# A change to a kernel

A Trainium2 kernel in raw Bass. Each change is traced through the code before it is run; then its result is given, and at the end why.

## The inputs

From the reference program:

~~~python
kernel_name = 'mk_decoder_preln_d2_seqx_r4_78df49'
~~~

The reference program's inputs, by name, type and shape:

~~~text
x: float32 [8, 256, 512]
ctx_2048: float32 [8, 256, 512]
mask_BxS2_ik0: int32 [8, 256]
L0_attn_w_qkv: float32 [1536, 512]
L0_attn_w_out: float32 [512, 512]
L0_attn_w_c1: float32 [128, 512]
L0_attn_w_c2: float32 [1, 128]
L0_xattn_Wq: float32 [512, 512]
L0_xattn_bq: float32 [512]
L0_xattn_Wk: float32 [512, 512]
L0_xattn_bk: float32 [512]
L0_xattn_Wv: float32 [512, 512]
L0_xattn_bv: float32 [512]
L0_xattn_Wo: float32 [512, 512]
L0_xattn_bo: float32 [512]
L0_xattn_ln_gamma: float32 [512]
L0_xattn_ln_beta: float32 [512]
L0_xattn_residual_scale: float32 []
L0_ffn_gate_weight: float32 [64, 512]
L0_ffn_Wg: float32 [64, 352, 512]
L0_ffn_Wu: float32 [64, 352, 512]
L0_ffn_Wd: float32 [64, 512, 352]
L0_ffn_Sg: float32 [704, 512]
L0_ffn_Su: float32 [704, 512]
L0_ffn_Sd: float32 [512, 704]
L1_attn_in_proj_w: float32 [1284, 512]
L1_attn_conv_w: float32 [768, 4]
L1_attn_conv_b: float32 [768]
L1_attn_dt_bias: float32 [4]
L1_attn_A_log: float32 [4]
L1_attn_D: float32 [4]
L1_attn_norm_w: float32 [512]
L1_attn_out_proj_w: float32 [512, 512]
L1_xattn_gamma: float32 []
L1_ffn_Wr: float32 [512, 8]
L1_ffn_br: float32 [8]
L1_ffn_W1: float32 [512, 2048]
L1_ffn_b1: float32 [2048]
L1_ffn_W2: float32 [2048, 512]
L1_ffn_b2: float32 [512]
L1_ffn_A1: float32 [8, 16, 512]
L1_ffn_B1: float32 [8, 2048, 16]
L1_ffn_A2: float32 [8, 16, 2048]
L1_ffn_B2: float32 [8, 512, 16]
~~~

## The kernel

This version passes the check below. Parts that the changes do not touch are left out, as marked.

~~~python
from contextlib import ExitStack
import numpy as np
import concourse.bass as bass
from concourse import mybir
ALU = mybir.AluOpType
ACT = mybir.ActivationFunctionType
AX = mybir.AxisListType
F32 = mybir.dt.float32
U32 = mybir.dt.uint32
I32 = mybir.dt.int32
F32R = mybir.dt.float32r
BF16 = mybir.dt.bfloat16
P = 128
NSEQ, S, D = 8, 256, 512
T = NSEQ * S
NT = S // P
KC = D // P
# ... lines 18 to 22 left out
QK_SCALE = float(np.float32(HD ** -0.5))
# ... lines 24 to 29 left out
E, M, TOPK = 64, 352, 6
NG, TG = 8, 3
EPG = E // NG
CAP = 192
# ... lines 34 to 36 left out
C_TILES = [(0, P), (P, CAP - P)]
SMALL = CAP - P
PRODUCTS = ((0, 0), (0, 1), (1, 0))
# ... lines 40 to 99 left out
def layernorm_stats(dve, sy, src, st, mv, before=None):
# ... lines 101 to 105 left out
def layernorm_apply(dve, sy, k, src, dst, mv, rstd):
    for j in range(NT):
        dve.wait_ge(sy["rstd_ready"], NT * k + j + 1)
        dve.tensor_scalar(dst[:, j, :], src[:, j, :], mv[:, j, 0:1], rstd[:, j:j + 1],
                          ALU.subtract, ALU.mult).then_inc(sy["normed_ready"], 1)
def layernorm_rows(dve, sy, k, src, dst, st, mv, rstd, before=None):
# ... lines 112 to 120 left out
    for kc in range(KC):
        ins = pe.transpose(bank[:, kc * P:(kc + 1) * P], src[:, j, kc * P:(kc + 1) * P], ident)
    return ins
def project_pe(pe, out, lhs_of, rhs_of, chunks=KC):
    for kc in range(chunks):
        ins = pe.matmul(out, lhs_of(kc), rhs_of(kc), start=(kc == 0), stop=(kc == chunks - 1))
# ... lines 127 to 136 left out
def shared_weights(nc, ctx):
    shapes = {"w_gate": [P, KC, E], "w_sg": [P, KC, MS], "w_su": [P, KC, MS], "w_sd": [P, len(MS_CHUNKS), D],
              "hr0": [P, NT, D]}
    return {n: ctx.enter_context(nc.sbuf_tensor(n, shape, F32)) for n, shape in shapes.items()}
def phase1(nc, sy, const, dr, held, nseq=NSEQ):
    with ExitStack() as ctx:
        def sb(name, shape, dt=F32):
            return ctx.enter_context(nc.sbuf_tensor(name, shape, dt))
# ... lines 145 to 154 left out
        hi = sb("hi", [P, NT])
# ... lines 156 to 159 left out
        hT2 = [sb(f"hT_{part}", [P, KC, S], F32R) for part in ("hi", "lo")]
# ... lines 161 to 178 left out
        ident, bank, bank_pair = const["ident"], const["bank"], const["bank_pair"]
# ... lines 180 to 343 left out
        def _(act):
            def split_hi(u, n):
# ... lines 346 to 352 left out
                act.activation(w_slot[u % 2][:, n, 0, :], raw_piece(u, n), ACT.Copy).then_inc(sy["w_hi"], 1)
            def cols_copy(at):
                for j in range(NT):
                    act.wait_ge(sy["rowsT_psum"], at + j + 1)
# ... lines 357 to 364 left out
            def values_copy(i, j):
                act.wait_ge(sy["v_psum"], due("v_psum", i, j + 1))
                act.activation(v[:, j, :], bank(6 + j)[:, :], ACT.Copy).then_inc(sy["v_ready"], 1)
# ... lines 368 to 377 left out
            for i in range(nseq):
                for c in range(2 * KC):
                    act.wait_ge(sy["qk_proj"], due("qk_proj", i, c + 1))
                    act.activation(qk_raw[:, c, :], bank(2 + c % 2)[:, 0:S], ACT.Copy,
                                   scale=-QK_SCALE if c < KC else 1.0).then_inc(sy["qk_raw_ready"], 1)
# ... lines 383 to 385 left out
                for n in range(LPAIRS):
# ... lines 387 to 390 left out
                    for k in range(2):
                        scores = bank_pair(2 * (n % 2))[:, k, :]
                        act.activation(probs[:, n % 3, k, 0:P], scores[:, 0:P], ACT.Exp, bias=smin[:, n, 0, k:k + 1],
                                       scale=-1.0, accum_out=ssum[:, c, 0, r + k:r + k + 1])
# ... lines 395 to 429 left out
        def _(pe):
            def rows_to_cols(src, normed, at):
                for j in range(NT):
                    pe.wait_ge(sy["normed_ready"], normed + j + 1)
                    transposes_pe(pe, ident, src, turned_bank(at, j), j).then_inc(sy["rowsT_psum"], 1)
# ... lines 435 to 479 left out
            def values(i, j):
# ... lines 481 to 483 left out
                products(bank(6 + j)[:, :], lambda p, kc: hT2[p][:, kc, j * P:(j + 1) * P],
                         lambda p, kc: w_slot[0][:, kc, p, :], PRODUCTS).then_inc(sy["v_psum"], 1)
            def scores(i, n):
# ... lines 487 to 493 left out
                for q0, k0, at, width in ((0, 0, 0, P), (P, WINDOW, P, BAND)):
                    for k in range(2):
                        rows = slice((2 * (n % 2) + k) * HD, (2 * (n % 2) + k + 1) * HD)
                        ins = pe.matmul(bank_pair(2 * (n % 2))[:, k, at:at + width], qk[rows, c, q0:q0 + P],
                                        qk[rows, KC + c, k0:k0 + width], start=False, stop=True,
                                        skip_group_check=True)
# ... lines 500 to 542 left out
            def cross_heads(i, c):
                pe.wait_ge(sy["xprobs_ready"], due("xprobs_ready", i, 2 * c + 2))
                for kt in range(NT):
                    for r in range(HPC):
                        hh = c * HPC + r
                        pe.matmul(bank(4 + c // 2)[r * HD:(r + 1) * HD, (c % 2) * S:(c % 2 + 1) * S],
                                  xv[:, kt, hh * HD:(hh + 1) * HD], xprobs[:, (hh // 2) % 4, kt, hh % 2, :],
                                  start=(kt == 0), stop=(kt == NT - 1), tile_position=(0, r * HD),
                                  skip_group_check=True)
                for kt in range(NT):
                    for r in range(HPC):
                        hh = c * HPC + r
                        ins = pe.matmul(bank(6)[r * HD:(r + 1) * HD, 0:S], one_hot[:, c, :],
                                        xprobs[:, (hh // 2) % 4, kt, hh % 2, :], start=(c == 0 and kt == 0),
                                        stop=(c == KC - 1 and kt == NT - 1), tile_position=(0, r * HD),
                                        skip_group_check=True)
# ... lines 559 to 629 left out
        def _(dve):
# ... lines 631 to 674 left out
            def split_lo(u, n):
                dve.wait_ge(sy["w_hi"], split_done(u, n))
                dve.tensor_tensor(w_slot[u % 2][:, n, 1, :], raw_piece(u, n), w_slot[u % 2][:, n, 0, :].bitcast(F32),
                                  ALU.subtract).then_inc(sy["w_lo"], 1)
            def cols_lo(at):
                for j in range(NT):
                    cols = slice(j * P, (j + 1) * P)
                    dve.wait_ge(sy["colsT_ready"], at + j + 1)
                    dve.tensor_tensor(hT2[1][:, :, cols], turned_bank(at, j)[:, :].rearrange("p (c t) -> p c t", c=KC),
                                      hT2[0][:, :, cols].bitcast(F32), ALU.subtract).then_inc(sy["colsT_lo"], 1)
# ... lines 685 to 772 left out
def shared_expert(nc, sy, const, dr, held, nseq=NSEQ):
    with ExitStack() as ctx:
        def sb(name, shape, dt=F32):
            return ctx.enter_context(nc.sbuf_tensor(name, shape, dt))
        def parts(name, shape):
            return [sb(f"{name}_{part}", shape, F32R) for part in ("hi", "lo")]
        NM = len(MS_CHUNKS)
# ... lines 780 to 788 left out
        th = sb("sth", [P, 2, S])
# ... lines 790 to 812 left out
        ident, bank = const["ident"], const["bank"]
# ... lines 814 to 860 left out
        def _(pool):
            def rows_lo(s, j):
                pool.wait_ge(sy["hThi_ready"], NT * s + j + 1)
                cols = slice(j * P, (j + 1) * P)
                pool.tensor_tensor(hT2[s % 2][1][:, :, cols], h32[s % 2][:, :, cols],
                                   hT2[s % 2][0][:, :, cols].bitcast(F32), ALU.subtract).then_inc(sy["hTlo_ready"], 1)
# ... lines 867 to 885 left out
            for n, (m, w) in enumerate(MS_CHUNKS):
                pool.wait_ge(sy["sd_hi"], n + 1)
                pool.tensor_tensor(sd2[1][0:w, n, :], w_sd[0:w, n, :], sd2[0][0:w, n, :].bitcast(F32), ALU.subtract
# ... lines 889 to 906 left out
        def _(act):
            def weights_hi(n):
                m, w = MS_CHUNKS[n]
                for gu in range(2):
                    act.activation(gu2[gu][0][:, :, m:m + w], raw[gu][:, :, m:m + w], ACT.Copy
                                   ).then_inc(sy["gu_hi"], 1)
                act.activation(sd2[0][0:w, n, :], w_sd[0:w, n, :], ACT.Copy).then_inc(sy["sd_hi"], 1)
            def turned(s, j):
                cols = slice(j * P, (j + 1) * P)
                act.wait_ge(sy["rowsT_psum"], NT * s + j + 1)
                act.activation(h32[s % 2][:, :, cols], TURNED, ACT.Copy).then_inc(sy["colsT_ready"], 1)
                act.wait_ge(sy["colsT_ready"], NT * s + j + 1)
                act.activation(hT2[s % 2][0][:, :, cols], h32[s % 2][:, :, cols], ACT.Copy
                               ).then_inc(sy["hThi_ready"], 1)
# ... lines 921 to 925 left out
            def act_hi(g):
                w = MS_CHUNKS[g % NM][1]
                act.wait_ge(sy["act_sh_ready"], g + 1)
                act.activation(a2[0][0:w, g % 3, :], a[0:w, g % 2, :], ACT.Copy).then_inc(sy["ahi_ready"], 1)
            weights_hi(0)
            for j in range(NT):
                turned(0, j)
            weights_hi(1)
            exponentials(0)
            for g in range(CHUNKS):
# ... lines 936 to 944 left out
                act.activation(th[0:w, g % 2, :], bank(2 + g % 2)[0:w, 0:S], ACT.Tanh, scale=0.5
# ... lines 946 to 948 left out
                if n < NT and s + 1 < nseq:
                    turned(s + 1, n)
# ... lines 951 to 953 left out
        def _(pe):
            def turn_rows(s, j):
# ... lines 956 to 959 left out
                transposes_pe(pe, ident, hr[s % 2], bank(1), j).then_inc(sy["rowsT_psum"], 1)
# ... lines 961 to 967 left out
            def counts(s):
                pe.wait_ge(sy["sel_ready"], s + 1)
                pe.matmul(places[:, 0, :], const["tri_lt"], sel[:, 0, :], start=True, stop=True)
                pe.matmul(places[:, 1, :], const["tri_lt"], sel[:, 1, :], start=True, stop=False)
                pe.matmul(places[:, 1, :], const["ones"], sel[:, 0, :], start=False, stop=True)
                pe.matmul(counted, const["ones"], sel[:, 0, :], start=True, stop=False)
                pe.matmul(counted, const["ones"], sel[:, 1, :], start=False, stop=True).then_inc(sy["pos_psum"], 1)
            def turn_last():
                pe.wait_ge(sy["slot_ready"], nseq)
                pe.transpose(last_rows, last_token, ident).then_inc(sy["last_psum"], 1)
            def gate_up(g):
# ... lines 979 to 984 left out
                for gu in range(2):
                    if s == 0:
                        pe.wait_ge(sy["gu_lo"], 2 * n + gu + 1)
                    for i, (wp, xp) in enumerate(PRODUCTS):
                        for kc in range(KC):
                            ins = pe.matmul(bank(2 + g % 2)[0:w, gu * S:(gu + 1) * S], gu2[gu][wp][:, kc, m:m + w],
                                            hT2[s % 2][xp][:, kc, :], start=(i == 0 and kc == 0),
                                            stop=(i == 2 and kc == KC - 1))
                ins.then_inc(sy["gate_psum"], 1)
            def down(g):
# ... lines 995 to 1001 left out
                for j in range(NT):
                    for i, (ap, wp) in enumerate(PRODUCTS):
                        ins = pe.matmul(down_bank(s, j)[:, :], a2[ap][0:w, g % 3, j * P:(j + 1) * P],
                                        sd2[wp][0:w, n, :], start=(n == 0 and i == 0),
# ... lines 1006 to 1028 left out
        def _(dve):
            def ln(ins):
                sy.link(dve, "dve_link", ins)
            def weights_lo(n):
                m, w = MS_CHUNKS[n]
                for gu in range(2):
                    dve.wait_ge(sy["gu_hi"], 2 * n + gu + 1)
                    dve.tensor_tensor(gu2[gu][1][:, :, m:m + w], raw[gu][:, :, m:m + w],
                                      gu2[gu][0][:, :, m:m + w].bitcast(F32), ALU.subtract).then_inc(sy["gu_lo"], 1)
            def gated(g):
# ... lines 1039 to 1043 left out
                ln(dve.scalar_tensor_tensor(out=a[0:w, g % 2, :], in0=th[0:w, g % 2, :], scalar=1.0,
# ... lines 1045 to 1047 left out
            def act_lo(g):
                w = MS_CHUNKS[g % NM][1]
                dve.wait_ge(sy["ahi_ready"], g + 1)
                dve.tensor_tensor(a2[1][0:w, g % 3, :], a[0:w, g % 2, :], a2[0][0:w, g % 3, :].bitcast(F32),
                                  ALU.subtract).then_inc(sy["alo_ready"], 1)
# ... lines 1053 to 1061 left out
            def negmax(s):
                dve.wait_ge(sy["router_psum"], NT * (s + 1))
                ln(dve.tensor_reduce(rm[:], logits, AX.X, ALU.max))
                dve.tensor_scalar(rm[:], rm[:], -1.0, None, ALU.mult).then_inc(sy["negmax_router"], 1)
            def groups(s):
# ... lines 1067 to 1069 left out
                ln(dve.tensor_reduce(gs[:].rearrange("p j g -> p (j g)"),
                                     sc[:].rearrange("p j (g e) -> p (j g) e", g=NG), AX.X, ALU.max))
# ... lines 1072 to 1081 left out
                ln(dve.tensor_reduce(gmask[:], geq[:], AX.X, ALU.add))
# ... lines 1083 to 1086 left out
            def experts(s):
# ... lines 1088 to 1102 left out
                dve.tensor_reduce(sel[:], eeq[:], AX.X, ALU.add).then_inc(sy["sel_ready"], 1)
            def slots_of_experts(s):
# ... lines 1105 to 1110 left out
                ln(dve.tensor_scalar(taken[:], pos[:], float(CAP - 1), float(DROPPED), ALU.is_ge, ALU.mult))
                ln(dve.scalar_tensor_tensor(out=pos[:], in0=pos[:], scalar=float(CAP - 1),
# ... lines 1113 to 1115 left out
            def slots(s):
# ... lines 1117 to 1119 left out
                ln(dve.tensor_reduce(slot_v[:, :, 0:TOPK], junk[:], AX.X, ALU.add))
# ... lines 1121 to 1132 left out
            for g in range(CHUNKS + 1):
# ... lines 1134 to 1158 left out
                if s == nseq - 1 and n == 4:
                    dve.wait_ge(sy["last_psum"], 1)
                    sy.link(dve, "last_link", dve.tensor_reduce(last_c[:], last_rows, AX.X, ALU.max))
                    dve.tensor_copy(last_i[:], last_c[:]).then_inc(sy["last_ready"], 1)
            out(nseq - 1)
            sy.end_turn(dve, 0, 1, "dve_link")
def phase2(nc, sy, const, dr, next_weights):
    with ExitStack() as ctx:
        def sb(name, shape, dt=F32):
            return ctx.enter_context(nc.sbuf_tensor(name, shape, dt))
        def parts(name, shape):
            return [[sb(f"{name}_{part}{b}", shape, F32R) for part in ("hi", "lo")] for b in range(2)]
        NM = len(M_CHUNKS)
        wgu = [sb(f"wgu{b}", [P, 2, KC, M]) for b in range(2)]
        wd = [sb(f"wd{q}", [P, NM, D]) for q in range(4)]
# ... lines 1174 to 1180 stand in the diff
        yo = [sb(f"yo{b}", [P, 2, D]) for b in range(2)]
        ident, bank = const["ident"], const["bank"]
        slot_token, expert_out = dr["slot_token"], dr["expert_out"]
        rows = dr["normed_rows"].rearrange("n s d -> (n s) d")
        tail = M - (NM - 1) * P
        block = ctx.enter_context(nc.Block())
        def quads(eng, step):
            for e in range(4):
                step(e, e // 2, e % 2, e < 2, e)
            with eng.Fori(1, E // 4 - 1) as n4:
                for q in range(4):
                    step(n4 * 4 + q, n4 * 2 + q // 2, q % 2, False, q)
# ... lines 1193 to 1199 stand in the diff
                sp.dma_start(idx[b][:, 0:1], slot_token[bass.ds(e * CAP, P)]).then_inc(sy[f"idx_in{b}"], 16)
                sp.dma_start(idx[b][0:CAP - P, 1:2], slot_token[bass.ds(e * CAP + P, CAP - P)]
                             ).then_inc(sy[f"idx_in{b}"], 16)
            def load_weights(e, b, q):
                sp.dma_start(wgu[b][:], dr["w_gu"][bass.ds(e, 1)].rearrange("o p t c m -> (o p) t c m")
                             ).then_inc(sy[f"ew_in{b}"], 16)
                sp.dma_start(wd[q][:, 0:NM - 1, :], dr["w_d"][bass.ds(e, 1), 0:(NM - 1) * P].rearrange(
                    "o (c p) n -> (o p) c n", p=P)).then_inc(sy[f"ew_in{b}"], 16)
                sp.dma_start(wd[q][0:tail, NM - 1, :], dr["w_d"][bass.ds(e, 1), (NM - 1) * P:M].rearrange(
                    "o p n -> (o p) n")).then_inc(sy[f"ew_in{b}"], 16)
            load_idx(0, 0)
            load_weights(0, 0, 0)
            def step(e, n, b, first, q):
# ... lines 1213 to 1217 left out
                if not first:
                    sp.wait_ge(sy["wgu_lo"], (e - 1) * 2)
                    sy.alone(sp)
                    sp.wait_ge(sy["wd_lo"], e - 1)
# ... lines 1222 to 1225 left out
            for dst, src in next_weights:
                sp.dma_start(dst, src).then_inc(sy["w3_in"], 16)
        @block.gpsimd
        def _(pool):
            def gather(e, n, b, first):
                pool.wait_ge(sy[f"idx_in{b}"], n * 32 + 32)
                sy.alone(pool)
                if not first:
                    pool.wait_ge(sy["exT_psum"], e - 1)
                    sy.alone(pool)
                for t, (c0, w) in enumerate(C_TILES):
                    pool.indirect_dma_start(
# ... lines 1238 to 1254 stand in the diff
                for gu in range(2):
                    act.activation(wgu2[b][0][:, gu], wgu[b][:, gu], ACT.Copy).then_inc(sy["wgu_hi"], 1)
            def hi_down(b, q):
                act.activation(wd2[b][0][:, 0:NM - 1, :], wd[q][:, 0:NM - 1, :], ACT.Copy)
                act.activation(wd2[b][0][0:tail, NM - 1, :], wd[q][0:tail, NM - 1, :], ACT.Copy
                               ).then_inc(sy["wd_hi"], 1)
# ... lines 1261 to 1271 stand in the diff
                    xT_copy(e + 1, 1 - b)
                if more and e is not E - 2:
                    hi_gu(n + 1, b)
                act.wait_ge(sy["edown_psum"], e + 1)
                if not first:
                    act.wait_ge(sy[f"eout{b}"], n * 48)
                act.activation(yo[b][:, 0, :], bank(5)[:, :], ACT.Copy, scale=0.5)
                act.activation(yo[b][:, 1, 0:D // 2], bank(6)[:, 0:D // 2], ACT.Copy, scale=0.5
                               ).then_inc(sy["eout_ready"], 1)
                act.wait_ge(sy["eout_ready"], e + 1)
                act.dma_start(expert_out[bass.ds(e * CAP, P)], yo[b][:, 0, :]).then_inc(sy[f"eout{b}"], 16)
                for half in range(2):
                    act.dma_start(expert_out[bass.ds(e * CAP + P, SMALL), half * (D // 2):(half + 1) * (D // 2)],
# ... lines 1285 to 1287 left out
            for b in range(2):
                for part in range(2):
                    act.activation(wd2[b][part][tail:P, NM - 1, :], wd[b][tail:P, NM - 1, :], ACT.Copy
                                   ).then_inc(sy["epad_ready"], 1)
                    act.activation(aT2[b][part][tail:P, NM - 1, :], act_rows[tail:P, NM - 1, :], ACT.Copy
                                   ).then_inc(sy["epad_ready"], 1)
            hi_down(0, 0)
            xT_copy(0, 0)
            hi_gu(0, 1)
            quads(act, step)
            act.wait_ge(sy["eout0"], 24 * E)
            act.wait_ge(sy["eout1"], 24 * E)
        @block.tensor
        def _(pe):
            def turn_rows(e, b, n, first):
# ... lines 1303 to 1312 stand in the diff
                for m, (m0, w) in enumerate(M_CHUNKS):
# ... lines 1314 to 1328 stand in the diff
                pe.wait_ge(sy["wd_lo"], e + 1)
                if not (first and b == 0):
                    pe.wait_ge(sy["eout_ready"], e)
                for m in range(NM):
                    pe.wait_ge(sy["eact_ready"], e * NM + (m + 1))
                    for i, (ap, wp) in enumerate(PRODUCTS):
                        pe.matmul(bank(5)[:, :], aT2[b][ap][:, m, 0:P], wd2[b][wp][:, m, :],
                                  start=(m == 0 and i == 0), stop=(m == NM - 1 and i == 2))
                for m in range(NM):
                    for half in range(2):
                        ins = pe.matmul(bank(6)[half * SMALL:(half + 1) * SMALL, 0:D // 2], act[:, m, P:CAP],
                                        wd[q][:, m, half * (D // 2):(half + 1) * (D // 2)],
                                        start=(m == 0), stop=(m == NM - 1),
                                        tile_position=(0, half * SMALL), skip_group_check=True)
                ins.then_inc(sy["edown_psum"], 1)
            pe.wait_ge(sy["ezero_ready"], 7)
            pe.wait_ge(sy["epad_ready"], 8)
            turn_rows(0, 0, 0, True)
            quads(pe, step)
        @block.vector
        def _(dve):
            for b in range(2):
                dve.memset(xg[b][CAP - P:P, 1, :], 0.0).then_inc(sy["ezero_ready"], 1)
            for q in range(4):
                dve.memset(wd[q][tail:P, NM - 1, :], 0.0).then_inc(sy["ezero_ready"], 1)
            dve.memset(act[tail:P, NM - 1, :], 0.0).then_inc(sy["ezero_ready"], 1)
            def lo_gu(e, b, gu):
                dve.wait_ge(sy["wgu_hi"], e * 2 + (gu + 1))
                dve.tensor_tensor(wgu2[b][1][:, gu], wgu[b][:, gu], wgu2[b][0][:, gu].bitcast(F32), ALU.subtract
# ... lines 1358 to 1376 stand in the diff
                    for gu in range(2):
                        lo_gu(e + 1, 1 - b, gu)
                if not (first and b == 0):
# ... lines 1380 to 1407 stand in the diff
MH = 4
XBC = D + 2 * P
NXBC = XBC // P
LH = 8
LD = S // LH
HPT = P // LD
LD_SCALE = float(np.float32(1.0) / np.sqrt(np.float32(LD)))
PAIRS = LH * 4 // 2
LE, LR, LK = 8, 16, 2
F = 2048
FC = F // P
SCALING = 2.0
# ... lines 1420 to 1423 left out
def mixers(nc, sy, const, dr, tiles, nseq=NSEQ):
    with ExitStack() as ctx:
        def sb(name, shape, dt=F32):
            return ctx.enter_context(nc.sbuf_tensor(name, shape, dt))
# ... lines 1428 to 1440 left out
        h2 = [[sb(f"h_{part}{b}", [P, NT, D], F32R) for part in ("hi", "lo")] for b in range(2)]
        cx2 = [[sb(f"cx_{part}{b}", [P, NT, D], F32R) for part in ("hi", "lo")] for b in range(2)]
# ... lines 1443 to 1449 left out
        def view(at, *shape):
            n = int(np.prod(shape))
            names = "abcd"[:len(shape)]
            return scratch[:, at:at + n].rearrange(f"p ({' '.join(names)}) -> p {' '.join(names)}",
# ... lines 1454 to 1464 left out
        ident, bank, bank_pair = const["ident"], const["bank"], const["bank_pair"]
# ... lines 1466 to 1531 left out
        def _(pool):
# ... lines 1533 to 1550 left out
            def norm(s, count):
                rstd_pool(pool, sy, count, mv[s % 2], ve[s % 2], rstd[s % 2], const["minus_half"])
            def triangles(k):
# ... lines 1554 to 1557 left out
                for m, (src, t) in enumerate(((tri_gt[:], 0), (tri_gt[:], 1), (tri_le[:, P:2 * P], 1))):
                    at = (b * NT + t) * MH + hd
                    ins = pool.tensor_scalar(trid[b][:, hd, m, :], src, dts[:, 9, at:at + 1], None, ALU.mult)
                ins.then_inc(sy["tri_ready"], 1)
            def context_low(s):
                pool.wait_ge(sy["cx_hi_ready"], s + 1)
                pool.tensor_tensor(cx2[s % 2][1][:], cx[:], cx2[s % 2][0][:].bitcast(F32), ALU.subtract
                                   ).then_inc(sy["cx_lo_ready"], 1)
            def gate_norm(k):
                b, hd = (k // MH) % 2, k % MH
                pool.wait_ge(sy["sumsq_ready"], k + 1)
                sums = by_tile(ssq[b])[:, :, hd]
                sy.link(pool, "pool_link", pool.tensor_scalar(sums, sums, 1.0 / P, EPS, ALU.mult, ALU.add))
                pool.tensor_tensor(by_tile(grstd[b])[:, :, hd], sums, const["minus_half"][:, 0:NT], ALU.pow
# ... lines 1572 to 1576 left out
            for p in range(npair):
                first, second = 2 * p, 2 * p + 1
                more = p + 1 < npair
                for n in range(GATHERS):
                    if more and p:
# ... lines 1582 to 1591 left out
                if more:
# ... lines 1593 to 1603 left out
        def _(act):
            def rows_copy(s):
                b = s % 2
                for j in range(NT):
                    act.wait_ge(sy["rowsT_psum"], 8 * (s // 2) + NT * b + j + 1)
                    act.activation(hT[b][:, :, j * P:(j + 1) * P],
                                   bank(2 * b + j).rearrange("p (c t) -> p c t", c=KC), ACT.Copy
                                   ).then_inc(sy["colsT_ready"], 1)
            def gated_copy(s):
                b = s % 2
                for j in range(NT):
                    act.wait_ge(sy["rowsT_psum"], 8 * (s // 2) + 4 + NT * b + j + 1)
                    act.activation(hT[b][:, :, j * P:(j + 1) * P], bank(j).rearrange("p (c t) -> p c t", c=KC), ACT.Copy
                                   ).then_inc(sy["colsT_ready"], 1)
            def time_steps(at, end, count):
                act.wait_ge(sy["dtabs_ready"], count)
                act.activation(dts[:, 2, at:end], dts[:, 1, at:end], ACT.Exp, scale=-1.0).then_inc(sy["dtexp_ready"], 1)
                act.wait_ge(sy["dtone_ready"], count)
                act.activation(dts[:, 4, at:end], dts[:, 3, at:end], ACT.Ln).then_inc(sy["dtln_ready"], 1)
            def convolved(seqs):
                chunks = [NXBC * s + c for s in seqs for c in range(NXBC)]
                for n in chunks + [chunks[-1] + 1]:
                    if n <= chunks[-1]:
                        b, c = (n // NXBC) % 2, n % NXBC
                        act.wait_ge(sy["xbc_psum"], n + 1)
                        act.activation(convh[b][:, c, :], bank(1 + n % 3)[:, 0:S], ACT.Identity,
                                       bias=conv_b[:, c:c + 1], scale=conv_w[:, c, 3:4])
                        act.activation(raw[b][:, c, :], bank(1 + n % 3)[:, 0:S], ACT.Copy).then_inc(sy["xbc_raw_ready"], 1)
                    if n > chunks[0]:
# ... lines 1633 to 1636 left out
                        act.activation(cth[:, (n - 1) % 2, :], convh[b][:, c, :], ACT.Tanh
                                       ).then_inc(sy["convtanh_ready"], 1)
            def gates(s):
# ... lines 1640 to 1642 left out
                for j in range(NT):
                    act.wait_ge(sy["z_psum"], NT * s + j + 1)
                    act.activation(xz[b][:, j, :], bank(4 + 2 * b + j), ACT.Tanh, scale=0.5
                                   ).then_inc(sy["ztanh_ready"], 1)
            def context_high(s):
                act.wait_ge(sy["cx_in"], 16 * (s + 1))
                act.activation(cx2[s % 2][0][:], cx[:], ACT.Copy).then_inc(sy["cx_hi_ready"], 1)
            def input_rows(s):
                b = s % 2
                act.wait_ge(sy["xrows_psum"], s + 1)
                act.activation(xr[b], bank(4 + b)[:, S:2 * S].rearrange("p (t d) -> p t d", t=NT), ACT.Copy
                               ).then_inc(sy["xrows_ready"], 1)
            def scaled_rows(s):
# ... lines 1656 to 1658 left out
                for t in range(NT):
                    for hd in range(MH):
                        at = (b * NT + t) * MH + hd
                        ins = act.activation(xdt[b][:, t, hd, :], xr[b][:, t, :], ACT.Copy, scale=dts[:, 8, at:at + 1])
# ... lines 1663 to 1675 left out
            def scaled(k):
                b, hd = (k // MH) % 2, k % MH
                act.wait_ge(sy["gated_norm"], k + 1)
                for j in range(NT):
                    head = y[b][:, j, hd * P:(hd + 1) * P]
                    ins = act.activation(head, head, ACT.Copy, scale=grstd[b][:, j * MH + hd:j * MH + hd + 1])
                    if hd == MH - 1:
                        ins.then_inc(sy["attn_ready"], 1)
            def high(s, j):
                act.wait_ge(sy["normed_ready"], NT * norm2(s) + j + 1)
                act.activation(h2[s % 2][0][:, j, :], h[s % 2][:, j, :], ACT.Copy, scale=-LD_SCALE
                               ).then_inc(sy["h_hi_ready"], 1)
            def copy_recips(s, g):
                act.wait_ge(sy["recT_psum"], NT * s + g + 1)
                act.activation(y[s % 2][:, g, :], bank(7 - g), ACT.Copy, scale=gamma).then_inc(sy["rec_ready"], 1)
            def exponentials(q):
# ... lines 1692 to 1696 left out
                for k in range(2):
                    act.activation(prob[:, q % 4, k, :], bank_pair(2 * (q % 2))[:, k, :], ACT.Exp,
                                   bias=smin[b][:, n, k:k + 1], scale=-1.0,
                                   accum_out=ssum[b][:, g, lc, r + k:r + k + 1]).then_inc(sy["sexp_ready"], 1)
            def turned_copy(q):
# ... lines 1702 to 1704 left out
                act.activation(probT[:, (q // 2) % 2, 2 * (q % 2), :], bank(4), ACT.Copy).then_inc(sy["sT_act"], 1)
# ... lines 1706 to 1754 left out
        def _(pe):
            def turn_rows(s):
                b = s % 2
                for j in range(NT):
                    pe.wait_ge(sy["normed_ready"], NT * norm1(s) + j + 1)
                    transposes_pe(pe, ident, h[b], bank(2 * b + j), j).then_inc(sy["rowsT_psum"], 1)
# ... lines 1761 to 1794 left out
            def decays(k):
# ... lines 1796 to 1802 left out
                pe.matmul(dec[:, 0:2 * P], tri[:, hd, 0, :], tri_le[:, 0:2 * P], start=False, stop=True,
                          skip_group_check=True)
                pe.matmul(dec[:, P:2 * P], tri[:, hd, 2, :], tri_le[:, 0:P], start=False, stop=True,
                          skip_group_check=True)
                pe.matmul(dec[:, 2 * P:3 * P], tri[:, hd, 1, :], tri_le[:, 0:P], start=False, stop=True,
                          skip_group_check=True).then_inc(sy["decay_psum"], 1)
# ... lines 1809 to 1937 left out
        def _(dve):
# ... lines 1939 to 1954 left out
            def apply(s, j, src, count):
                b = s % 2
                dve.wait_ge(sy["rstd_ready"], NT * count + j + 1)
                dve.tensor_scalar(h[b][:, j, :], src[:, j, :], mv[b][:, j, 0:1], rstd[b][:, j:j + 1],
                                  ALU.subtract, ALU.mult).then_inc(sy["normed_ready"], 1)
# ... lines 1960 to 2090 left out
            for p in range(npair):
                first, second = 2 * p, 2 * p + 1
                more = p + 1 < npair
# ... lines 2094 to 2165 left out
def lora_ffn(nc, sy, const, dr, norms, nseq=NSEQ):
    with ExitStack() as ctx:
        def sb(name, shape, dt=F32):
            return ctx.enter_context(nc.sbuf_tensor(name, shape, dt))
        def parts(name, shape):
            return [sb(f"{name}_{part}", shape, F32R) for part in ("hi", "lo")]
# ... lines 2172 to 2191 left out
        ident, bank = const["ident"], const["bank"]
# ... lines 2193 to 2265 left out
        def _(act):
# ... lines 2267 to 2275 left out
            def mask_copy(s, j):
                act.wait_ge(sy["f_maskT_psum"], NT * s + j + 1)
                act.activation(maskT[s % 2][:, :, j * P:(j + 1) * P], TURNED, ACT.Copy).then_inc(sy["f_maskT"], 1)
            def m_hi(s):
                act.wait_ge(sy["f_m"], s + 1)
                act.activation(m2[s % 2][0][:], mf[:], ACT.Copy).then_inc(sy["f_m_hi"], 1)
            def up_hi(f):
                act.wait_ge(sy[f"f_up_in{f % RAW}"], 16 * (f // RAW + 1))
                act.activation(up2[0][:, f, :], up_raw[:, f % RAW, :], ACT.Copy).then_inc(sy["f_up_hi"], 1)
# ... lines 2285 to 2295 left out
            def w2_hi(g):
# ... lines 2297 to 2299 left out
                act.activation(w22[0][:, g % LAG, :], w2_raw[:, g % RAW, :], ACT.Copy).then_inc(sy["f_w2_hi"], 1)
            def ca_hi(g):
# ... lines 2302 to 2304 left out
                act.activation(ca2[0][:, g % LAG], act2[:, g % LAG], ACT.Copy).then_inc(sy["f_ca_hi"], 1)
            def mix_hi(g):
# ... lines 2307 to 2309 left out
                act.activation(mix2[0][:, g % LAG, :], mixf[:, g % LAG, :], ACT.Copy).then_inc(sy["f_mix_hi"], 1)
            def t2m_hi(s):
                act.wait_ge(sy["f_t2m"], s + 1)
                act.activation(t2m2[0][:], t2f[:, 0, :], ACT.Copy).then_inc(sy["f_t2m_hi"], 1)
            act.wait_ge(sy["f_fixed_in"], 16 * 4)
            act.activation(fixed2[0][:], fixed_raw, ACT.Copy).then_inc(sy["f_fixed_hi"], 1)
# ... lines 2316 to 2346 left out
        def _(pe):
            def turn_rows(s, j):
# ... lines 2349 to 2353 left out
                transposes_pe(pe, ident, xin, bank(5), j).then_inc(sy["f_hT_psum"], 1)
# ... lines 2355 to 2384 left out
            def lora(g, which, done):
                s, f = g // FC, g % FC
                for i, (wp, mp) in enumerate(PRODUCTS):
                    ins = pe.matmul(hidden(g), b1l_at(wp, f), m2[s % 2][mp][:, which, :], start=False, stop=(i == 2),
                                    skip_group_check=True)
# ... lines 2390 to 2447 left out
        def _(dve):
# ... lines 2449 to 2478 left out
            def masked(s):
# ... lines 2480 to 2482 left out
                dve.tensor_tensor(mf[:, 1, :], mf[:, 1, :], mf[:, 0, :], ALU.subtract).then_inc(sy["f_m"], 1)
# ... lines 2484 to 2487 left out
            def up_lo(f):
                dve.wait_ge(sy["f_up_hi"], f + 1)
                dve.tensor_tensor(up2[1][:, f, :], up_raw[:, f % RAW, :], up2[0][:, f, :].bitcast(F32),
                                  ALU.subtract).then_inc(sy["f_up_lo"], 1)
# ... lines 2492 to 2495 left out
            def w2_lo(g):
                dve.wait_ge(sy["f_w2_hi"], g + 1)
                dve.tensor_tensor(w22[1][:, g % LAG, :], w2_raw[:, g % RAW, :], w22[0][:, g % LAG, :].bitcast(F32),
                                  ALU.subtract).then_inc(sy["f_w2_lo"], 1)
# ... lines 2500 to 2503 left out
            def mix_lo(g):
                dve.wait_ge(sy["f_mix_hi"], g + 1)
                dve.tensor_tensor(mix2[1][:, g % LAG, :], mixf[:, g % LAG, :], mix2[0][:, g % LAG, :].bitcast(F32),
                                  ALU.subtract).then_inc(sy["f_mix_lo"], 1)
# ... lines 2508 to 2572 left out
def constants(nc, sy, ctx):
    ident = ctx.enter_context(nc.sbuf_tensor("ident", [P, P], F32))
    iota_t = ctx.enter_context(nc.sbuf_tensor("iota_row", [P, E], F32))
    minus_half = ctx.enter_context(nc.sbuf_tensor("minus_half", [P, 16], F32))
    psum = ctx.enter_context(nc.psum_tensor("psum", [P, 8, 512], F32))
# ... lines 2578 to 2596 left out
def program(nc, dr, phases=(1, 2, 3), nseq=NSEQ):
    with ExitStack() as ctx:
        sy = Sync(nc, ctx)
        for n in ("turn_done", "turn_go"):
            sy[n]
        const = constants(nc, sy, ctx)
# ... lines 2603 to 2692 left out
~~~

## The check

Each version is built for the chip and then run in the instruction-level simulator with its race detector on. The run must end, and the outputs must be finite and agree with the reference within bounds. A version can fail by a data race, a semaphore race, a deadlock, NaN or inf, wrong values, a read of memory that it has not written, or a refusal by the build. The simulator fills memory that was never written with NaN and refuses most reads of bytes that still belong to an earlier tile. The race detector takes semaphore waits and drains, with what follows from them, as order. Queue order serves between TensorE's matmuls and transposes, except in the row-tile case below; on another engine it does not order a compute instruction's write after an earlier compute instruction's read, whatever the distance. It also counts as data races, when nothing orders them, two engines on one PSUM bank and 32-partition quadrant, reads included; two matmuls from different row tiles of one tiling mode into one bank and quadrant; and two Pool instructions in which different Q7 cores both read or both write the same 16 partitions, the cores being counted from each operand's start partition. A wait on an engine's compute instruction covers its earlier compute instructions. Most reads of SBUF or PSUM bytes last written under another tensor's name are refused, padding included.

## Change 1, to the kernel above

~~~diff
--- before.py
+++ after.py
@@ -1174,7 +1174,8 @@
         wgu2, wd2 = parts("wgu", [P, 2, KC, M]), parts("wd", [P, NM, D])
         idx = [sb(f"idx{b}", [P, 2], I32) for b in range(2)]
         xg = [sb(f"xg{b}", [P, 2, D]) for b in range(2)]
-        xT2 = parts("xT", [P, KC, CAP])
+        xT2 = [sb(f"xT{b}", [P, KC, 2, CAP], F32R) for b in range(2)]
+        esum = [sb(f"esum{gu}", [P, NM - 1, CAP]) for gu in range(2)]
         th, act = sb("eth", [P, NM, CAP]), sb("eact", [P, NM, CAP])
         act_rows = act
         aT2 = parts("aT", [P, NM, CAP])
@@ -1193,7 +1194,10 @@
             for e in range(E - 4, E):
                 step(e, e // 2, e % 2, False, e % 4)
         def turned(t):
-            return bank(t)[:, :].rearrange("p (c t) -> p c t", c=2)[:, :, 0:CAP]
+            at = bank(0)[:, :] if t == 0 else bank(6)[:, D // 2:D]
+            return at.rearrange("p (c t) -> p c t", c=KC)
+        def sums(m, gu):
+            return (bank(1 + 2 * m + gu), 0) if m < NM - 1 else (bank(7), gu * CAP)
         @block.sync
         def _(sp):
             def load_idx(e, b):
@@ -1238,17 +1242,25 @@
                         out=xg[b][0:w, t, :], out_offset=None, in_=rows,
                         in_offset=bass.IndirectOffsetOnAxis(ap=idx[b][0:w, t:t + 1], axis=0)
                     ).then_inc(sy[f"xg_in{b}"], 16)
+            def lo_down(e, b, q):
+                pool.wait_ge(sy["wd_hi"], e + 1)
+                pool.tensor_tensor(wd2[b][1][:, 0:NM - 1, :], wd[q][:, 0:NM - 1, :],
+                                   wd2[b][0][:, 0:NM - 1, :].bitcast(F32), ALU.subtract)
+                pool.tensor_tensor(wd2[b][1][0:tail, NM - 1, :], wd[q][0:tail, NM - 1, :],
+                                   wd2[b][0][0:tail, NM - 1, :].bitcast(F32), ALU.subtract).then_inc(sy["wd_lo"], 1)
             def step(e, n, b, first, q):
                 if e is not E - 1:
                     gather(e + 1, n + b, 1 - b, first and b == 0)
+                    lo_down(e + 1, 1 - b, (q + 1) % 4)
             gather(0, 0, 0, True)
+            lo_down(0, 0, 0)
             quads(pool, step)
         @block.scalar
         def _(act):
             def xT_copy(e, b):
                 act.wait_ge(sy["exT_psum"], e + 1)
-                for t in range(2):
-                    ins = act.activation(xT2[b][0][:, 2 * t:2 * t + 2, :], turned(t), ACT.Copy)
+                for t, (c0, w) in enumerate(C_TILES):
+                    ins = act.activation(xT2[b][:, :, 0, c0:c0 + w], turned(t), ACT.Copy)
                 ins.then_inc(sy["exT_hi"], 1)
             def hi_gu(n, b):
                 act.wait_ge(sy[f"ew_in{b}"], n * 48 + 48)
@@ -1261,11 +1273,15 @@
             def step(e, n, b, first, q):
                 more = e is not E - 1
                 for m, (m0, w) in enumerate(M_CHUNKS):
-                    act.wait_ge(sy["egu_psum"], e * NM + (m + 1))
+                    if m < NM - 1:
+                        act.wait_ge(sy["egsum_ready"], e * (NM - 1) + (m + 1))
+                        gate = esum[0][0:w, m, :]
+                    else:
+                        act.wait_ge(sy["egu_psum"], e * NM + (m + 1))
+                        gate = sums(m, 0)[0][0:w, 0:CAP]
                     if not (first and b == 0):
                         act.wait_ge(sy["egate_ready"], e * NM + (m + 1 - NM))
-                    act.activation(th[0:w, m, :], bank(2 + m)[0:w, 0:CAP], ACT.Tanh, scale=0.5
-                                   ).then_inc(sy["etanh_ready"], 1)
+                    act.activation(th[0:w, m, :], gate, ACT.Tanh, scale=0.5).then_inc(sy["etanh_ready"], 1)
                     if more and m == 0:
                         hi_down(1 - b, (q + 1) % 4)
                 if more:
@@ -1303,10 +1319,9 @@
                 pe.wait_ge(sy[f"xg_in{b}"], n * 32 + 32)
                 if not first:
                     pe.wait_ge(sy["exT_lo"], e)
-                for kc in range(KC):
-                    for t in range(2):
-                        at = (kc % 2) * 2 * P + t * P
-                        ins = pe.transpose(bank(kc // 2)[:, at:at + P], xg[b][:, t, kc * P:(kc + 1) * P], ident)
+                for t, (c0, w) in enumerate(C_TILES):
+                    for kc in range(KC):
+                        ins = pe.transpose(turned(t)[:, kc, :], xg[b][0:w, t, kc * P:(kc + 1) * P], ident[0:w, 0:w])
                 ins.then_inc(sy["exT_psum"], 1)
             def step(e, n, b, first, q):
                 pe.wait_ge(sy["exT_lo"], e + 1)
@@ -1314,15 +1329,26 @@
                     if not (first and b == 0):
                         pe.wait_ge(sy["eact_ready"], e * NM + (m + 1 - NM))
                     for gu in range(2):
-                        for i, (wp, xp) in enumerate(PRODUCTS):
-                            if m == 0 and i == 0:
-                                pe.wait_ge(sy["wgu_hi"], e * 2 + (gu + 1))
-                            if m == 0 and wp:
+                        to, at = sums(m, gu)
+                        if m == 0:
+                            pe.wait_ge(sy["wgu_hi"], e * 2 + (gu + 1))
+                        if m < NM - 1:
+                            for kc in range(KC):
+                                pe.matmul(to[0:w, 0:2 * CAP], wgu2[b][0][:, gu, kc, m0:m0 + w],
+                                          xT2[b][:, kc, :, :].rearrange("p i t -> p (i t)"),
+                                          start=(kc == 0), stop=False, skip_group_check=True)
+                            if m == 0:
                                 pe.wait_ge(sy["wgu_lo"], e * 2 + (gu + 1))
                             for kc in range(KC):
-                                ins = pe.matmul(bank(2 + m)[0:w, gu * CAP:(gu + 1) * CAP],
-                                                wgu2[b][wp][:, gu, kc, m0:m0 + w], xT2[b][xp][:, kc, :],
-                                                start=(i == 0 and kc == 0), stop=(i == 2 and kc == KC - 1))
+                                ins = pe.matmul(to[0:w, 0:CAP], wgu2[b][1][:, gu, kc, m0:m0 + w],
+                                                xT2[b][:, kc, 0, :], start=False, stop=(kc == KC - 1),
+                                                skip_group_check=True)
+                        else:
+                            for i, (wp, xp) in enumerate(PRODUCTS):
+                                for kc in range(KC):
+                                    ins = pe.matmul(to[0:w, at:at + CAP], wgu2[b][wp][:, gu, kc, m0:m0 + w],
+                                                    xT2[b][:, kc, xp, :], start=(i == 0 and kc == 0),
+                                                    stop=(i == 2 and kc == KC - 1))
                     ins.then_inc(sy["egu_psum"], 1)
                 if e is not E - 1:
                     turn_rows(e + 1, 1 - b, n + b, False)
@@ -1358,19 +1384,10 @@
                                   ).then_inc(sy["wgu_lo"], 1)
             def xT_lo(e, b):
                 dve.wait_ge(sy["exT_hi"], e + 1)
-                for t in range(2):
-                    ins = dve.tensor_tensor(xT2[b][1][:, 2 * t:2 * t + 2, :], turned(t),
-                                            xT2[b][0][:, 2 * t:2 * t + 2, :].bitcast(F32), ALU.subtract)
+                for t, (c0, w) in enumerate(C_TILES):
+                    ins = dve.tensor_tensor(xT2[b][:, :, 1, c0:c0 + w], turned(t),
+                                            xT2[b][:, :, 0, c0:c0 + w].bitcast(F32), ALU.subtract)
                 ins.then_inc(sy["exT_lo"], 1)
-            def lo_down(e, b, part, q):
-                if part == 0:
-                    dve.wait_ge(sy["wd_hi"], e + 1)
-                    dve.tensor_tensor(wd2[b][1][:, 0:NM - 1, :], wd[q][:, 0:NM - 1, :],
-                                      wd2[b][0][:, 0:NM - 1, :].bitcast(F32), ALU.subtract)
-                else:
-                    dve.tensor_tensor(wd2[b][1][0:tail, NM - 1, :], wd[q][0:tail, NM - 1, :],
-                                      wd2[b][0][0:tail, NM - 1, :].bitcast(F32), ALU.subtract
-                                      ).then_inc(sy["wd_lo"], 1)
             def step(e, n, b, first, q):
                 more = e is not E - 1
                 if more:
@@ -1380,28 +1397,34 @@
                     dve.wait_ge(sy["edown_psum"], e)
                     sy.alone(dve)
                 for m, (m0, w) in enumerate(M_CHUNKS):
-                    g, hi, lo = bank(2 + m), aT2[b][0][0:w, m, :], aT2[b][1][0:w, m, :]
+                    hi, lo = aT2[b][0][0:w, m, :], aT2[b][1][0:w, m, :]
                     at = e * NM + (m + 1)
+                    if m < NM - 1:
+                        gate, up = esum[0][0:w, m, :], esum[1][0:w, m, :]
+                        dve.wait_ge(sy["egu_psum"], at)
+                        for gu in range(2):
+                            both = sums(m, gu)[0][0:w, 0:2 * CAP].rearrange("p (i t) -> p t i", i=2)
+                            dve.tensor_reduce(esum[gu][0:w, m, :], both, AX.X, ALU.add
+                                              ).then_inc(sy[("egsum_ready", "eusum_ready")[gu]], 1)
+                        dve.wait_ge(sy["eusum_ready"], e * (NM - 1) + (m + 1))
+                    else:
+                        gate, up = (sums(m, gu)[0][0:w, gu * CAP:(gu + 1) * CAP] for gu in range(2))
                     dve.wait_ge(sy["etanh_ready"], at)
                     dve.scalar_tensor_tensor(out=act[0:w, m, :], in0=th[0:w, m, :], scalar=1.0,
-                                             in1=g[0:w, 0:CAP], op0=ALU.add, op1=ALU.mult
+                                             in1=gate, op0=ALU.add, op1=ALU.mult
                                              ).then_inc(sy["egate_ready"], 1)
                     dve.wait_ge(sy["egate_ready"], at)
-                    dve.tensor_tensor(act[0:w, m, :], act[0:w, m, :], g[0:w, CAP:2 * CAP], ALU.mult
+                    dve.tensor_tensor(act[0:w, m, :], act[0:w, m, :], up, ALU.mult
                                       ).then_inc(sy["eup_ready"], 1)
                     dve.wait_ge(sy["eup_ready"], at)
                     dve.tensor_copy(hi, act[0:w, m, :]).then_inc(sy["ehi_ready"], 1)
                     dve.wait_ge(sy["ehi_ready"], at)
                     dve.tensor_tensor(lo, act[0:w, m, :], hi.bitcast(F32), ALU.subtract
                                       ).then_inc(sy["eact_ready"], 1)
-                    if more and m < 2:
-                        lo_down(e + 1, 1 - b, m, (q + 1) % 4)
                 if more:
                     xT_lo(e + 1, 1 - b)
             for gu in range(2):
                 lo_gu(0, 0, gu)
-            for part in range(2):
-                lo_down(0, 0, part, 0)
             xT_lo(0, 0)
             quads(dve, step)
 CONV = 4
~~~

### Trace

1. The hunks, in order.
- Tiles: `xT2` becomes two `[P, KC, 2, CAP]` F32R tiles, with the part index moved inside; `esum` is new, two tiles `[P, 2, 192]`.
- `turned(t)`: t=0 is bank 0 as 4x128; t=1 is bank 6 columns 256:512 as 4x64. `sums(m, gu)`: banks 1,2 (m=0), 3,4 (m=1), bank 7 at 0 or 192 (m=2).
- Pool: takes `lo_down`, counting `wd_lo`.
- ACT: `xT_copy` goes by `C_TILES`; tanh reads `esum[0]` or bank 7.
- PE: transposes of 128 and 64 rows; gate/up matmuls with 384 moving columns.
- DVE: `xT_lo` goes by tiles, `lo_down` is gone, `tensor_reduce` goes into `esum`, with new semaphores `egsum_ready` and `eusum_ready`.

2. Shapes. NM is 3 (M=352, tail 96). `xT2[b][:, kc, :, :]` is `[128, 2, 192]`, flattened to 384 moving columns. Output `to[0:w, 0:384]` is 1536 bytes, inside one 2 KiB bank. For t=1 the transpose takes `xg[b][0:64, 1, 128 columns]` with `ident[0:64, 0:64]` and gives `[128, 64]`, matching `turned(1)[:, kc, :]`. The copies move `[128, 4, 128]` and `[128, 4, 64]` on both sides. Shapes close.

3. Numbers for m<2. Columns 0:192 take Whi·xhi and 192:384 take Whi·xlo, both with `start=(kc == 0)`; then Wlo·xhi is added to 0:192 with start False, onto bits set by the first matmul. The reduce over `"p (i t) -> p t i"` adds the two halves. Together these are the three `PRODUCTS`. For m=2, gu=1 starts in bank 7 after gu=0's group is complete; the clear removes only bits, not data. Values close.

4. Does Pool's `lo_down` race with PE on `wd2[1-b][1]`? Pool for e+1 waits `wd_hi` at e+2. ACT posts that in its step e from `hi_down(1 - b, ...)`, after its step e-1 waited `edown_psum` at e, which covers PE's last use of that buffer, in step e-1. Closed by `act.wait_ge(sy["edown_psum"], e + 1)`. The operands are SBUF and start at partition 0, so each Q7 core keeps to its own partitions. Readers wait `wd_lo` at e+1. Pool in step e gathers e+1 before `lo_down(e+1)`, so PE's `turn_rows(e+1)` is not held behind it: no cycle.

5. `esum`: `egsum_ready` reaches e*2+m+1 and ACT waits exactly that. `esum[0][m]` is rewritten a step later, after DVE waited `etanh_ready`; `esum[1]` is read by the multiply whose `eup_ready` DVE waits. The gate product reads `esum[0]` after `etanh_ready`, which implies `egsum_ready`. The PE rewrite of banks 1 to 4 waits for the earlier step's `eact_ready`. Bank 7 has ACT reading first, then DVE after `etanh_ready`. These close.

6. Space: `xT2` was 4 x 3072 bytes and is 2 x 6144, unchanged. `esum` adds 2 x 1536 = 3072 bytes per partition. The total cannot be formed, since tiles held outside the phase are in lines left out.

7. Bank 6 now has two tenants. The down matmul writes `bank(6)[half * SMALL:(half + 1) * SMALL, 0:D // 2]` over partitions 0 to 127; `turned(1)` occupies columns 256:512 on the same 128 partitions. The Trainium skill's PSUM page puts the collision at bank x 32-partition quadrant, whatever the columns, so disjoint columns give no protection. Who orders the two?

8. Trip e=0, PE: it waits `exT_lo` at 1, runs the gate/up matmuls, then `turn_rows(1, 1, 0, False)`. That waits `xg_in1` and `exT_lo` at 0, writes banks 0 and 6, and posts `exT_psum` = 2. It then waits `wd_lo` at 1 and `eact_ready` at 1, 2, 3, with bank 5 matmuls, followed directly by six bank 6 matmuls. No other wait stands between.
DVE, step 0: for m=2 it posts `eact_ready` = 3, and only afterwards enters `xT_lo(1, 1)`: it waits `exT_hi` at 2, then reads `turned(0)` and `turned(1)`, the latter from bank 6.
The wait that releases PE's bank 6 matmuls, `eact_ready` at 3, is posted before DVE's bank 6 read begins. The wait that would cover the read, `exT_lo` at 2, stands at the head of PE's step 1, after those matmuls. In the other direction DVE waits only for `exT_hi`, which follows from `exT_psum` = 2, posted before the down matmuls. Thus neither precedes the other.

9. ACT has the same exposure. After its tanh for m=2 it runs `xT_copy(1, 1)`, waiting `exT_psum` at 2, and reads bank 6. PE's path to the bank 6 matmuls passes through `etanh_ready` = 3, posted before that copy; `wd_lo` at 1 is older still. No edge.

10. Could an older semaphore cover it? For e=0 the `eout_ready` wait is skipped; for a middle trip, e=10, it asks for 10, which is ACT's step 9 output. `xT_copy(11)` lies in ACT's step 10. Still no edge. For e=63 there is no next transpose, so that trip alone is free of this pair. The printed diff and the printed down block leave no unseen line in PE's span from `turn_rows` to `edown_psum`.

11. A second pair: ACT reads `bank(6)[:, 0:D // 2]` into `yo` in step e, posting `eout_ready` = e+1. PE's step e+1 runs `turn_rows(e+2)` into bank 6 before `pe.wait_ge(sy["eout_ready"], e)` of that step. Its earlier waits are `exT_lo` e+2, `wgu_hi`, `wgu_lo` and `eact_ready`. The first goes back to `xT_copy(e+1)`, which ACT issues before its `yo` copies. `eact_ready` up to (e+1)*3 belongs to step e. So this pair is also unordered.

12. Weighing. Arithmetic, shapes, Pool handover and the new counters hold. The fault met first is bank 6 in expert 0: PE's down matmuls against ACT's and DVE's reads of `turned(1)`, with no semaphore path either way, so the detector has an unordered pair on any schedule. The `yo` read against the next transposes comes second. The forecast is a data race by a PSUM bank conflict.

Verdict before the run: it fails with a data race (chance of passing: 4 in 100).

### Result

The version failed with a data race.

~~~text
PsumBankConflict: PSUM bank conflict (core 0): PE WRITE(psum) and the earlier Activation READ(psum) both use PSUM bank 6, partitions 0-31, and nothing orders them: the earlier instruction is Activation instruction #745 and engine PE is only synchronized with Activation instructions through #743.
Prior Instruction I-12284 : ACT Activation out=[dt.float32r@xT1_set+128:[[1536, 128], [384, 4], [1, 64]]] in=[dt.float32@psum_set+3328:[[4096, 128], [1, 256]], 0, 1, 0] func=ActivationFunctionType.Copy  update:S[exT_hi]++1
Current Instruction I-12812 :  PE Matmult out=[dt.float32@psum_set+3072:[[4096, 64], [1, 256]]] in=[dt.float32@wd0_set:[[1536, 128], [1, 256]], dt.float32@eact_set+128:[[576, 128], [1, 64]]] start_tensor_calc=True stop_tensor_calc=False tile_size=(128, 64) tile_position=(0, 0) 
~~~

## Trying a fix

Step 9 found this pair: #745 is `xT_copy(1, 1)` reading `turned(1)` (offset 3328, column 256 of bank 6), and I-12812 is expert 0's down matmul at offset 3072. PE needs `exT_lo` at e+2, covering DVE too; step 11's pair needs `eout_ready` before `turn_rows`.

~~~diff
--- before.py
+++ after.py
@@ -1351,9 +1351,9 @@
                                                     stop=(i == 2 and kc == KC - 1))
                     ins.then_inc(sy["egu_psum"], 1)
+                if not (first and b == 0):
+                    pe.wait_ge(sy["eout_ready"], e)
                 if e is not E - 1:
                     turn_rows(e + 1, 1 - b, n + b, False)
                 pe.wait_ge(sy["wd_lo"], e + 1)
-                if not (first and b == 0):
-                    pe.wait_ge(sy["eout_ready"], e)
                 for m in range(NM):
                     pe.wait_ge(sy["eact_ready"], e * NM + (m + 1))
@@ -1361,4 +1361,6 @@
                         pe.matmul(bank(5)[:, :], aT2[b][ap][:, m, 0:P], wd2[b][wp][:, m, :],
                                   start=(m == 0 and i == 0), stop=(m == NM - 1 and i == 2))
+                if e is not E - 1:
+                    pe.wait_ge(sy["exT_lo"], e + 2)
                 for m in range(NM):
                     for half in range(2):
~~~

DVE posts `exT_lo` e+2 after waiting `exT_hi` e+2, so the new wait covers both readers of `turned(1)`; the `yo` read then follows through `edown_psum`. The moved `eout_ready` wait puts that read before the next transposes. Neither count needs the PE work it holds back: `exT_psum` e+2 comes earlier, `eout_ready` e needs only `edown_psum` e. No space is added. A fault in unseen lines or later trips remains the risk. Chance of passing: 86 in 100.

The patched version passed the check.

The pass, in the simulator and not on a chip, confirms step 9's pair gone; neither hunk ran alone. It cures the fault, giving up overlap: bank 6 matmuls follow both reads of the next expert's `turned(1)`, and all transposes follow the earlier expert's `yo` reads. The moved wait could stand before t=1's transposes alone; the last expert has none. "`eout_ready` e needs only `edown_psum` e" is false: ACT's output step also has `act.wait_ge(sy[f"eout{b}"], n * 48)`. That wait is for earlier stores and not for the PE work held back, so the conclusion stands.

## Why change 1 failed

The deciding rule, on the Trainium skill's PSUM page and in the message, is bank and quadrant whatever the columns. The page measured a TensorE write against a ScalarE read raising `PSUM_COLLISION` with wrong data, so on a chip the copy can come out wrong when the two overlap. In the first kernel `turned(t)` was `bank(t)`, so bank 6 held no transposes.

The trace in hindsight. Steps 7 to 9 decided it; step 9 names the message's pair. Step 8 is false in "`exT_lo` at 0": `turn_rows(1, 1, 0, False)` runs `pe.wait_ge(sy["exT_lo"], e)` with e=1, so 1. The finding stands, since 1 still precedes `xT_copy(1, 1)`. Step 11's list of waits omits `xg_in`, on which `turn_rows` also waits; that chain runs through Pool's gather and SP, and some of SP's lines are left out. The message confirms ACT's pair; step 8's DVE pair and step 11's `yo` pair were not run separately. The patched version keeps `turned(1)` in bank 6 and orders all three. Through `edown_psum` it also orders ACT's `yo` read after DVE's read of `turned(1)`, two reads of bank 6 that the trace does not list as a pair. Its pass bears out in the simulator steps 3 to 5, and settles the doubt of step 6, on sums, Pool handover, `esum` and space.

To carry over. When a change moves a buffer into the free columns of a PSUM bank, list every engine's access to that bank and quadrant and find the waits that order each pair from two different engines, or from two TensorE row tiles of one tiling mode, because disjoint columns give no protection.
